# Reordering of scalar, vector and tensor engine work around the key-sum, query and output phases of a group-norm linear-attention kernel, with finer semaphore steps

A Trainium2 kernel in raw Bass, reviewed for correctness before it was run.

## The reference

~~~python
import numpy as np
import jax
import jax.numpy as jnp
def _softmax(x, axis=-1):
    return jax.nn.softmax(x, axis=axis)
def _gelu(x):
    return jax.nn.gelu(x, approximate=True)
def _silu(x):
    return jax.nn.silu(x)
def _sigmoid(x):
    return jax.nn.sigmoid(x)
def _layernorm(x, axis=-1, eps=1e-5):
    m = jnp.mean(x, axis=axis, keepdims=True)
    v = jnp.var(x, axis=axis, keepdims=True)
    return (x - m) / jnp.sqrt(v + eps)
def _scatter_add(tgt, idx, src, axis=0):
    return tgt.at[idx].add(src)
def _segment_sum(src, seg, n):
    return jax.ops.segment_sum(src, seg, n)
kernel_name = 'mk_conv_preact_d1_conv_nchw256_8faacb'
def setup_inputs(seed: int = 0):
    np.random.seed(seed)
    _w = jnp.asarray
    def _rec_inputs():
        import jax
        import jax.numpy as jnp
        _gk = jax.random.key(seed)
        x = -0.0003929 + 0.9999 * jax.random.normal(jax.random.fold_in(_gk, 1), (16, 256, 64, 64), jnp.float32)
        return x
    x = _rec_inputs()
    def _L0_conv_setup():
        import jax, jax.numpy as jnp
        import numpy as np
        EPS = 1e-05
        BN_EPS = 1e-05
        key = jax.random.key(seed)
        ks = jax.random.split(key, 7)
        B, C, H, W = (16, 256, 64, 64)
        return {'x': jax.random.normal(ks[0], (B, C, H, W), dtype=jnp.float32), 'w_qkv': jax.random.normal(ks[1], (3 * C, C), dtype=jnp.float32) * C ** (-0.5), 'w_proj': jax.random.normal(ks[2], (C, C), dtype=jnp.float32) * C ** (-0.5), 'bn_gamma': jax.random.uniform(ks[3], (C,), dtype=jnp.float32, minval=0.5, maxval=1.5), 'bn_beta': jax.random.normal(ks[4], (C,), dtype=jnp.float32) * 0.1, 'bn_mean': jax.random.normal(ks[5], (C,), dtype=jnp.float32) * 0.1, 'bn_var': jax.random.uniform(ks[6], (C,), dtype=jnp.float32, minval=0.5, maxval=1.5)}
    _L0_conv_all = _L0_conv_setup()
    _L0_conv_in = {k: v for k, v in _L0_conv_all.items() if k in ('w_qkv', 'w_proj', 'bn_gamma', 'bn_beta', 'bn_mean', 'bn_var', )}
    del _L0_conv_all
    return {
        "x": x,
        "L0_conv_w_qkv": _L0_conv_in["w_qkv"],
        "L0_conv_w_proj": _L0_conv_in["w_proj"],
        "L0_conv_bn_gamma": _L0_conv_in["bn_gamma"],
        "L0_conv_bn_beta": _L0_conv_in["bn_beta"],
        "L0_conv_bn_mean": _L0_conv_in["bn_mean"],
        "L0_conv_bn_var": _L0_conv_in["bn_var"],
    }
def reference(x, L0_conv_w_qkv, L0_conv_w_proj, L0_conv_bn_gamma, L0_conv_bn_beta, L0_conv_bn_mean, L0_conv_bn_var):
    import jax
    import jax.numpy as jnp
    def _L0_conv_ref(x, w_qkv, w_proj, bn_gamma, bn_beta, bn_mean, bn_var):
        import jax, jax.numpy as jnp
        import numpy as np
        EPS = 1e-05
        BN_EPS = 1e-05
        B, C, H, W = x.shape
        N = H * W
        xf = x.reshape(B, C, N)
        qkv = jnp.einsum('oc,bcn->bon', w_qkv, xf)
        qkv = qkv.reshape(B, C, 3, N).transpose(0, 3, 1, 2)
        q = jax.nn.relu(qkv[..., 0])
        k = jax.nn.relu(qkv[..., 1])
        v = qkv[..., 2]
        v = jnp.concatenate([v, jnp.ones((B, N, 1), dtype=v.dtype)], axis=-1)
        kv = jnp.einsum('bnc,bnv->bcv', k, v)
        out = jnp.einsum('bnc,bcv->bnv', q, kv)
        out = out[..., :-1] / (out[..., -1:] + EPS)
        out = out.transpose(0, 2, 1)
        y = jnp.einsum('oc,bcn->bon', w_proj, out)
        scale = bn_gamma / jnp.sqrt(bn_var + BN_EPS)
        y = (y - bn_mean[:, None]) * scale[:, None] + bn_beta[:, None]
        return y.reshape(B, C, H, W)
    def _gn(v, G=32, eps=1e-5):
        B_, C_, H_, W_ = v.shape
        g = v.reshape(B_, G, C_ // G, H_, W_)
        m = jnp.mean(g, axis=(2, 3, 4), keepdims=True)
        s = jnp.var(g, axis=(2, 3, 4), keepdims=True)
        return ((g - m) / jnp.sqrt(s + eps)).reshape(v.shape)
    def _ln_c(v, eps=1e-6):
        m = jnp.mean(v, axis=1, keepdims=True)
        s = jnp.var(v, axis=1, keepdims=True)
        return (v - m) / jnp.sqrt(s + eps)
    def _ln_t(v, eps=1e-5):
        m = jnp.mean(v, axis=-1, keepdims=True)
        s = jnp.var(v, axis=-1, keepdims=True)
        return (v - m) / jnp.sqrt(s + eps)
    def _to_tokens(v):
        B_, C_, H_, W_ = v.shape
        return v.reshape(B_, C_, H_ * W_).transpose(0, 2, 1)
    def _from_tokens(t, like):
        B_, C_, H_, W_ = like.shape
        return t.transpose(0, 2, 1).reshape(B_, C_, H_, W_)
    x = x + _L0_conv_ref(_gn(x), L0_conv_w_qkv, L0_conv_w_proj, L0_conv_bn_gamma, L0_conv_bn_beta, L0_conv_bn_mean, L0_conv_bn_var)
    return x
_drawn_inputs = setup_inputs
def setup_inputs(seed=0):
    import zlib
    import numpy as np
    out = dict(_drawn_inputs(seed))
    spreads = {}
    factors = {'L0_conv_w_qkv': 3.001, 'L0_conv_w_proj': 3.057, 'L0_conv_bn_var': 3.514}
    for name, (base, spread) in spreads.items():
        noise = np.random.default_rng([zlib.crc32(name.encode()), seed]).standard_normal(out[name].shape)
        drawn = base * np.exp(spread * noise) if base else spread * noise
        out[name] = jnp.asarray(drawn.astype(out[name].dtype))
    for name, factor in factors.items():
        out[name] = (out[name] * factor).astype(out[name].dtype)
    return out
~~~

## The kernel before

This version passed the check below.

~~~python
import concourse.bass as bass
import numpy as np
from concourse import mybir
from contextlib import ExitStack
F32 = mybir.dt.float32
F16 = mybir.dt.float16
ALU = mybir.AluOpType
ACT = mybir.ActivationFunctionType
AX = mybir.AxisListType.X
P = 128
GROUPS = 32
GN_EPS = 1e-5
BN_EPS = 1e-5
ATT_EPS = 1e-5
TINY = 1e-30
def attention_program(nc, x, w_qkv, w_proj, gamma, beta, bn_mean, bn_var, out):
    B, C, HH, WW = x.shape
    N = HH * WW
    H = C // P
    PER = C // GROUPS
    CH = 512
    NCH = N // CH
    PAIR = 2 * P
    NP = N // PAIR
    KAPPA = 1.0 / (4 * N)
    C1 = C + 1
    CB = CH // P
    P1 = P + 1
    TP = P + 16
    xd = x.rearrange("b (h p) y z -> b p h (y z)", p=P)
    od = out.rearrange("b (h p) y z -> b p h (y z)", p=P)
    wqkv_d = w_qkv.rearrange("(h p j) i -> p h (j i)", p=P, j=3)
    wproj_d = w_proj.rearrange("(h p) i -> p h i", p=P)
    ctx = ExitStack()
    with ctx:
        def sb(name, shape, dt=F32):
            return ctx.enter_context(nc.sbuf_tensor(name, shape, dt))
        def sem(name):
            return ctx.enter_context(nc.semaphore(name))
        xs = sb("xs", [P, 2, H, N])
        xsp = sb("xsp", [P, 2, NCH, 2, H, CH], F16)
        xn = sb("xn", [P, 2, H, CH])
        khi = sb("khi", [P, 2, 2, C], F16)
        klo = sb("klo", [P, 2, 2, C], F16)
        xt = sb("xt", [P, NCH, 2, H, CB, TP], F16)
        work = sb("work", [P, 16 * C])
        yt = work[:, 0:8 * C].rearrange("p (s g n c) -> p s g n c", s=2, g=2, n=2)
        q_split = work[:, 8 * C:16 * C].bitcast(F16).rearrange("p (l s h c) -> p l s h c", l=2, s=2, h=H)
        qhi, qlo = q_split[:, 0], q_split[:, 1]
        w3 = work[:, 0:6 * C].rearrange("p (h c) -> p h c", h=H)
        wn = work[:, 6 * C:10 * C].rearrange("p (j h c) -> p j h c", j=2, h=H)
        wp = work[:, 10 * C:12 * C].rearrange("p (h c) -> p h c", h=H)
        wpt = work[:, 12 * C:14 * C].rearrange("p (h c) -> p h c", h=H)
        pv = work[:, 14 * C:16 * C].rearrange("p (h c) -> p h c", h=H)
        rden = sb("rden", [P, 2, 2])
        den = sb("den", [P, 2, 2])
        kx = sb("kx", [P, H, H, P1])
        kxt = sb("kxt", [P, H, C])
        mt = sb("mt", [P, H, 2, C + 2], F16)
        wqh = sb("wqh", [P, H, C], F16)
        wql = sb("wql", [P, H, C], F16)
        wkh = sb("wkh", [P, H, C], F16)
        wkl = sb("wkl", [P, H, C], F16)
        pvt = sb("pvt", [P, H, C])
        ident = sb("ident", [P, P])
        bn = sb("bn", [P, 4, H])
        rmax = sb("rmax", [P, 2, H])
        rinv = sb("rinv", [P, 2, H])
        pmax = sb("pmax", [P, H])
        pinv = sb("pinv", [P, H])
        rr = sb("rr", [P, H])
        rrm = sb("rrm", [P, 1])
        rall = sb("rall", [P, 1])
        rallc = sb("rallc", [P, 1])
        rallinv = sb("rallinv", [P, 1])
        rho = sb("rho", [P, H])
        deps = sb("deps", [P, 1])
        bs = sb("bs", [P, 8, H])
        oscale = sb("oscale", [P, H])
        obias = sb("obias", [P, H])
        bst = sb("bst", [P, H, NCH, 6])
        cst = sb("cst", [P, 32])
        cstT = sb("cstT", [P, 32])
        gsum = sb("gsum", [P, 32 // PER])
        gexp = sb("gexp", [P, 2, 32])
        gdev = sb("gdev", [P, 32])
        gsq = sb("gsq", [P, 32])
        gsum2 = sb("gsum2", [P, 32 // PER])
        gback = sb("gback", [P, 2, 32])
        gvar = sb("gvar", [P, H])
        gstd = sb("gstd", [P, H])
        nr = sb("nr", [P, 4, H])
        gmean = sb("gmean", [P, H])
        grstd = sb("grstd", [P, H])
        ps = ctx.enter_context(nc.psum_tensor("ps", [P, 8, 512], F32))
        def ps_k(slot):
            return ps[:, 4 + 2 * slot, :].rearrange("p (n c) -> p n c", n=2)
        def ps_sum(h):
            return ps[:, h, 0:H * P1].rearrange("p (g c) -> p g c", g=H)
        ps_kxt = ps[:, 4, :].rearrange("p (g c) -> p g c", g=H)
        ps_m = ps[:, 6, :].rearrange("p (h c) -> p h c", h=H)
        s_w3 = sem("s_w3")
        s_wp = sem("s_wp")
        s_w = sem("s_w")
        s_id = sem("s_id")
        s_wabs = sem("s_wabs")
        s_wt = sem("s_wt")
        s_wthi = sem("s_wthi")
        s_wtlo = sem("s_wtlo")
        s_pv = sem("s_pv")
        s_pvn = sem("s_pvn")
        s_rrm = sem("s_rrm")
        s_rall = sem("s_rall")
        s_bnv = sem("s_bnv")
        s_bnsqrt = sem("s_bnsqrt")
        s_consts = sem("s_consts")
        s_set = sem("s_set")
        s_first = [sem(f"s_first{j}") for j in range(NCH)]
        s_load = sem("s_load")
        s_store = sem("s_store")
        s_bst = sem("s_bst")
        s_stat = sem("s_stat")
        s_gvar = sem("s_gvar")
        s_gstd = sem("s_gstd")
        s_xn = sem("s_xn")
        s_xhi = sem("s_xhi")
        s_xlo = sem("s_xlo")
        s_stood = sem("s_stood")
        s_stood_v = sem("s_stood_v")
        s_xt = sem("s_xt")
        s_kx = sem("s_kx")
        s_khi = sem("s_khi")
        s_klo = sem("s_klo")
        s_sum = sem("s_sum")
        s_kx0 = sem("s_kx0")
        s_kx1 = sem("s_kx1")
        s_kxT = sem("s_kxT")
        s_kxt = sem("s_kxt")
        s_m = sem("s_m")
        s_mhi = sem("s_mhi")
        s_mlo = sem("s_mlo")
        s_mk = sem("s_mk")
        s_q = sem("s_q")
        s_qhi = sem("s_qhi")
        s_qlo = sem("s_qlo")
        s_y = sem("s_y")
        s_dsum = sem("s_dsum")
        s_rden = sem("s_rden")
        s_yt = sem("s_yt")
        s_fin = sem("s_fin")
        s_out = sem("s_out")
        s_xb = sem("s_xb")
        SMALL_LOADS = 4
        FIRST_SPLITS = ((3,), (4,), (5,), (6, 7))
        block = ctx.enter_context(nc.Block())
        @block.sync
        def _(sp):
            def load(b, slot, c0, landed=s_load):
                sp.dma_start(xs[:, slot, :, bass.ds(c0, CH)],
                             xd[b, :, :, bass.ds(c0, CH)]).then_inc(landed, 16)
            def transpose(b, j, slot):
                sp.wait_ge(s_xlo, NCH * b + j + 1)
                sp.sem_inc(s_stood, 1)
                if not isinstance(b, int) or b:
                    sp.wait_ge(s_sum, NP * b)
                    sp.sem_inc(s_stood, 1)
                if not isinstance(b, int) or b or j:
                    sp.wait_ge(s_xt, 16 * (NCH * b + j))
                    sp.sem_inc(s_stood, 1)
                sp.dma_start_transpose(xt[:, j].rearrange("p s h n c -> p (s h n) c")[:, :, 0:P],
                                       xsp[:, slot, j].rearrange("p s h c -> p (s h c)")
                                       ).then_inc(s_xt, 16)
            def store(b, j, slot):
                sp.wait_ge(s_out, 2 + H * (b * NCH + j + 1))
                sp.dma_start(od[b, :, :, bass.ds(j * CH, CH)],
                             xs[:, slot, :, bass.ds(j * CH, CH)]).then_inc(s_store, 16)
            sp.dma_start(w3[:, :, :], wqkv_d).then_inc(s_w3, 16)
            for j in range(NCH):
                load(0, 0, j * CH, s_first[j])
            for j in range(NCH):
                transpose(0, j, 0)
                if j:
                    sp.wait_ge(s_load, 16 * j)
                load(1, 1, j * CH)
            with sp.Fori(0, B - 2) as b:
                slot = b & 1
                with sp.Fori(0, NCH) as j:
                    transpose(b + 1, j, 1 - slot)
                    store(b, j, slot)
                    sp.wait_ge(s_load, 16 * (NCH * (b + 1) + j))
                    sp.sem_inc(s_stood, 1)
                    sp.wait_ge(s_store, 16 * (b * NCH + j + 1))
                    load(b + 2, slot, j * CH)
            with sp.Fori(0, NCH) as j:
                transpose(B - 1, j, (B - 1) & 1)
                store(B - 2, j, (B - 2) & 1)
            with sp.Fori(0, NCH) as j:
                store(B - 1, j, (B - 1) & 1)
            sp.wait_ge(s_store, 16 * NCH * B)
        @block.gpsimd
        def _(pool):
            nc.gpsimd.memset(ident[:, :], 0.0).then_inc(s_id, 1)
            pool.wait_ge(s_id, 1)
            nc.gpsimd.affine_select(out=ident[:, :], in_=ident[:, :], compare_op=ALU.not_equal, fill=1.0,
                                    base=0, pattern=[[-1, P]], channel_multiplier=1).then_inc(s_id, 1)
            pool.wait_ge(s_rrm, 1)
            nc.gpsimd.partition_all_reduce(rall[:, :], rrm[:, :], P, bass.bass_isa.ReduceOp.max
                                           ).then_inc(s_rall, 1)
            def split_lo(b, j, slot, buf):
                pool.wait_ge(s_xhi, b * NCH + j + 1)
                nc.gpsimd.tensor_tensor(xsp[:, slot, j, 1], xn[:, buf], xsp[:, slot, j, 0], ALU.subtract
                                        ).then_inc(s_xlo, 1)
            with pool.Fori(0, B) as b:
                with pool.Fori(0, NCH // 2) as i:
                    split_lo(b, 2 * i, b & 1, 0)
                    split_lo(b, 2 * i + 1, b & 1, 1)
        @block.scalar
        def _(act):
            act.dma_start(wp[:, :, :], wproj_d).then_inc(s_wp, 16)
            for n, v in enumerate((gamma, beta, bn_mean, bn_var)):
                act.dma_start(bn[:, n, :], v.rearrange("(h p) -> p h", p=P),
                              allow_slow_non_contiguous=True).then_inc(s_w, 16)
            for n, dst in enumerate((wqh, wkh, wpt)):
                act.wait_ge(s_wt, n + 1)
                nc.scalar.copy(dst[:, :, :], ps[:, 2 + n, :].rearrange("p (g c) -> p g c", g=H)
                               ).then_inc(s_wthi, 1)
            act.sem_inc(s_yt, 1)
            act.wait_ge(s_bnv, 1)
            nc.scalar.activation(bs[:, 1, :], bs[:, 0, :], ACT.Sqrt).then_inc(s_bnsqrt, 1)
            def group_std(b):
                act.wait_ge(s_gvar, b + 1)
                nc.scalar.activation(gstd[:, :], gvar[:, :], ACT.Sqrt).then_inc(s_gstd, 1)
            def split_hi(b, j, slot, buf):
                act.wait_ge(s_xn, b * NCH + j + 1)
                nc.scalar.copy(xsp[:, slot, j, 0], xn[:, buf]).then_inc(s_xhi, 1)
            def k_hi(b, t, slot):
                act.wait_ge(s_kx, b * NP + t + 1)
                if not isinstance(t, int) or t >= 2:
                    act.wait_ge(s_sum, b * NP + t - 1)
                nc.scalar.activation(khi[:, slot], ps_k(slot), ACT.Relu).then_inc(s_khi, 1)
            def add_bias(b, j, slot):
                act.wait_ge(s_xlo, b * NCH + j + 1)
                for h in range(H):
                    last = nc.scalar.activation(xs[:, slot, h, bass.ds(j * CH, CH)],
                                                xs[:, slot, h, bass.ds(j * CH, CH)],
                                                ACT.Identity, bias=obias[:, h:h + 1], scale=1.0)
                last.then_inc(s_xb, 1)
            def q_hi(b, j, h, slot):
                act.wait_ge(s_q, H * (b * NCH + j) + h + 1)
                nc.scalar.activation(qhi[:, slot, h, :], ps[:, 2 + h, :], ACT.Relu).then_inc(s_qhi, 1)
            def divide(b, j, g, slot):
                act.wait_ge(s_rden, 2 * (b * NCH + j) + g + 1)
                for n in range(2):
                    last = nc.scalar.activation(yt[:, slot, g, n, :], ps[:, 4 + 2 * g + n, 0:C], ACT.Copy,
                                                scale=rden[:, g, n:n + 1])
                last.then_inc(s_yt, 1)
            def image(b, prepare, first=False):
                slot, other = b & 1, 1 - (b & 1)
                for t in range(2):
                    if t:
                        k_hi(b, t, t)
                        if not first:
                            split_hi(b, NCH - 1, slot, 1)
                    if first:
                        for j in FIRST_SPLITS[t]:
                            split_hi(0, j, 0, j % 2)
                add_bias(b, 0, slot)
                if first:
                    for t in range(2, 4):
                        k_hi(b, t, t % 2)
                        for j in FIRST_SPLITS[t]:
                            split_hi(0, j, 0, j % 2)
                    add_bias(b, 1, slot)
                with act.Fori(2 if first else 1, NCH - 1) as i:
                    k_hi(b, 2 * i, 0)
                    k_hi(b, 2 * i + 1, 1)
                    add_bias(b, i, slot)
                if prepare:
                    group_std(b + 1)
                k_hi(b, NP - 2, 0)
                k_hi(b, NP - 1, 1)
                add_bias(b, NCH - 1, slot)
                act.wait_ge(s_sum, NP * (b + 1))
                nc.scalar.activation(kx[:, 0], ps_sum(0), ACT.Copy,
                                     scale=rho[:, 0:1]).then_inc(s_kx0, 1)
                q_hi(b, 0, 0, 0)
                q_hi(b, 0, 1, 0)
                q_hi(b, 1, 0, 1)
                act.wait_ge(s_m, b + 1)
                nc.scalar.copy(mt[:, :, 0, 0:C], ps_m).then_inc(s_mhi, 1)
                q_hi(b, 1, 1, 1)
                divide(b, 0, 0, 0)
                divide(b, 0, 1, 0)
                def chunk(j, odd):
                    q_hi(b, j + 1, 0, 1 - odd)
                    if prepare:
                        split_hi(b + 1, j - 1, other, 1 - odd)
                    divide(b, j, 0, odd)
                    q_hi(b, j + 1, 1, 1 - odd)
                    divide(b, j, 1, odd)
                with act.Fori(0, NCH // 2 - 1) as i:
                    chunk(2 * i + 1, 1)
                    chunk(2 * i + 2, 0)
                divide(b, NCH - 1, 0, 1)
                divide(b, NCH - 1, 1, 1)
                if prepare:
                    split_hi(b + 1, NCH - 2, other, 0)
                    k_hi(b + 1, 0, 0)
            group_std(0)
            split_hi(0, 0, 0, 0)
            split_hi(0, 1, 0, 1)
            k_hi(0, 0, 0)
            split_hi(0, 2, 0, 0)
            act.wait_ge(s_wt, 4)
            nc.scalar.copy(pvt[:, :, :], ps[:, 7, :].rearrange("p (g c) -> p g c", g=H)
                           ).then_inc(s_wthi, 1)
            act.wait_ge(s_consts, 1)
            image(0, True, first=True)
            with act.Fori(1, B - 1) as b:
                image(b, True)
            image(B - 1, False)
        @block.vector
        def _(dve):
            set_up = [0]
            def step(ins):
                set_up[0] += 1
                ins.then_inc(s_set, 1)
                dve.wait_ge(s_set, set_up[0])
            V = nc.vector
            for n in range(2):
                V.memset(xt[:, n * NCH // 2:(n + 1) * NCH // 2].rearrange("p j s h n c -> p (j s h n) c")[:, :, P:P1],
                         1.0).then_inc(s_out, 1)
            def weights_scale():
                dve.wait_ge(s_w3, 16)
                for h in range(H):
                    step(V.tensor_reduce(rmax[:, :, h], w3[:, h, 0:2 * C].rearrange("p (j i) -> p j i", j=2),
                                         AX, ALU.max, apply_absolute_value=True))
                step(V.tensor_scalar_max(rmax[:, :, :], rmax[:, :, :], TINY))
                step(V.reciprocal(rinv[:, :, :], rmax[:, :, :]))
                for j in range(2):
                    for h in range(H):
                        V.tensor_scalar(wn[:, j, h, :], w3[:, h, j * C:(j + 1) * C], rinv[:, j, h:h + 1], None,
                                        ALU.mult).then_inc(s_wabs, 1)
                step(V.tensor_tensor(rr[:, :], rmax[:, 0, :], rmax[:, 1, :], ALU.mult))
                V.tensor_reduce(rrm[:, :], rr[:, :], AX, ALU.max).then_inc(s_rrm, 1)
            def batch_variance():
                dve.wait_ge(s_w, 16 * SMALL_LOADS)
                V.tensor_scalar(bs[:, 0, :], bn[:, 3, :], BN_EPS, None, ALU.add).then_inc(s_bnv, 1)
            def split_weights():
                for n, (hi, lo) in enumerate(((wqh, wql), (wkh, wkl))):
                    dve.wait_ge(s_wthi, n + 1)
                    V.tensor_tensor(lo[:, :, :], ps[:, 2 + n, :].rearrange("p (g c) -> p g c", g=H),
                                    hi[:, :, :], ALU.subtract).then_inc(s_wtlo, 1)
            def projection():
                dve.wait_ge(s_pv, 1)
                ps_pv = ps[:, 5, :].rearrange("p (h c) -> p h c", h=H)
                step(V.tensor_reduce(pmax[:, :], ps_pv, AX, ALU.max, apply_absolute_value=True))
                step(V.tensor_scalar_max(pmax[:, :], pmax[:, :], TINY))
                step(V.reciprocal(pinv[:, :], pmax[:, :]))
                for h in range(H):
                    V.tensor_scalar(pv[:, h, :], ps_pv[:, h, :], pinv[:, h:h + 1], None,
                                    ALU.mult).then_inc(s_pvn, 1)
            def vectors():
                dve.wait_ge(s_bnsqrt, 1)
                step(V.reciprocal(bs[:, 2, :], bs[:, 1, :]))
                newton(V, step, bs[:, 2, :], bs[:, 0, :], bs[:, 3, :], bs[:, 4, :], bs[:, 5, :])
                step(V.tensor_tensor(bs[:, 6, :], bs[:, 5, :], bn[:, 0, :], ALU.mult))
                step(V.tensor_tensor(bs[:, 7, :], bs[:, 6, :], bn[:, 2, :], ALU.mult))
                step(V.tensor_tensor(obias[:, :], bn[:, 1, :], bs[:, 7, :], ALU.subtract))
                step(V.tensor_tensor(oscale[:, :], pmax[:, :], bs[:, 6, :], ALU.mult))
                dve.wait_ge(s_rall, 1)
                step(V.tensor_scalar_max(rallc[:, :], rall[:, :], TINY))
                step(V.reciprocal(rallinv[:, :], rallc[:, :]))
                step(V.tensor_scalar(rho[:, :], rr[:, :], rallinv[:, 0:1], KAPPA, ALU.mult, ALU.mult))
                V.tensor_scalar(deps[:, :], rallinv[:, :], ATT_EPS * KAPPA, None, ALU.mult).then_inc(s_consts, 1)
                dve.wait_ge(s_consts, 1)
            def channel_stats(slot, j, h):
                V.bn_stats(bst[:, h, j, :], xs[:, slot, h, bass.ds(j * CH, CH)]).then_inc(s_bst, 1)
            STAT_STEPS = 17
            def group_stats(b):
                done = [0]
                def step(ins, read_next=True):
                    done[0] += 1
                    ins.then_inc(s_stat, 1)
                    if read_next:
                        dve.wait_ge(s_stat, STAT_STEPS * b + done[0])
                def first():
                    dve.wait_ge(s_bst, H * NCH * (b + 1))
                    step(V.memset(cst[:, 2 * H:], 0.0), False)
                    for h in range(H):
                        step(V.bn_aggr(cst[:, 2 * h:2 * h + 2], bst[:, h, :, :].rearrange("p n s -> p (n s)")),
                             h == H - 1)
                    step(V.transpose(cstT[:, :], cst[:, :]))
                    groups = "p (g e) -> p g e"
                    step(V.reduce_sum(gsum[:, :], cstT[:, :].rearrange(groups, e=PER), AX))
                    step(V.tensor_scalar(gexp[:, 0, :].rearrange(groups, e=PER),
                                         gsum[:, :].unsqueeze(2).to_broadcast([P, 32 // PER, PER]),
                                         1.0 / PER, None, ALU.mult))
                def second():
                    groups = "p (g e) -> p g e"
                    step(V.tensor_tensor(gdev[:, :], cstT[:, :], gexp[:, 0, :], ALU.subtract))
                    step(V.tensor_tensor(gsq[:, :], gdev[:, :], gdev[:, :], ALU.mult))
                    step(V.reduce_sum(gsum2[:, :], gsq[:, :].rearrange(groups, e=PER), AX))
                    step(V.tensor_scalar(gexp[:, 1, :].rearrange(groups, e=PER),
                                         gsum2[:, :].unsqueeze(2).to_broadcast([P, 32 // PER, PER]),
                                         1.0 / PER, None, ALU.mult))
                    step(V.transpose(gback[:, :, :].rearrange("p s c -> p (s c)"),
                                     gexp[:, :, :].rearrange("p s c -> p (s c)")))
                    step(V.tensor_copy(gmean[:, :], gback[:, 0, 0:2 * H:2]))
                    V.scalar_tensor_tensor(gvar[:, :], gback[:, 0, 1:2 * H:2], GN_EPS, gback[:, 1, 0:2 * H:2],
                                           ALU.add, ALU.add).then_inc(s_gvar, 1)
                def third():
                    dve.wait_ge(s_gstd, b + 1)
                    step(V.reciprocal(nr[:, 0, :], gstd[:, :]))
                    newton(V, step, nr[:, 0, :], gvar[:, :], nr[:, 1, :], nr[:, 2, :], grstd[:, :])
                    assert done[0] == STAT_STEPS
                return first, second, third
            def normalise(b, j, slot, buf):
                if not isinstance(b, int) or b > 0 or not isinstance(j, int) or j >= 2:
                    dve.wait_ge(s_xlo, b * NCH + j - 1)
                    dve.sem_inc(s_stood_v, 1)
                for h in range(H):
                    last = V.tensor_scalar(xn[:, buf, h, :], xs[:, slot, h, bass.ds(j * CH, CH)],
                                           gmean[:, h:h + 1], grstd[:, h:h + 1], ALU.subtract, ALU.mult)
                last.then_inc(s_xn, 1)
            def k_lo(b, t, slot):
                dve.wait_ge(s_khi, b * NP + t + 1)
                V.scalar_tensor_tensor(klo[:, slot], ps_k(slot), 0.0, khi[:, slot],
                                       ALU.max, ALU.subtract).then_inc(s_klo, 1)
            def q_lo(b, j, h, slot):
                dve.wait_ge(s_qhi, H * (b * NCH + j) + h + 1)
                V.scalar_tensor_tensor(qlo[:, slot, h, :], ps[:, 2 + h, :], 0.0, qhi[:, slot, h, :],
                                       ALU.max, ALU.subtract).then_inc(s_qlo, 1)
            def denominators(b, j, g):
                pair = 2 * (b * NCH + j) + g
                dve.wait_ge(s_y, pair + 1)
                V.tensor_scalar(den[:, g, :], ps[:, 4 + 2 * g:6 + 2 * g, C], deps[:, 0:1], None,
                                ALU.add).then_inc(s_dsum, 1)
                dve.wait_ge(s_dsum, pair + 1)
                V.reciprocal(rden[:, g, :], den[:, g, :]).then_inc(s_rden, 1)
            def finish(b, j, slot):
                dve.wait_ge(s_fin, b * NCH + j + 1)
                for h in range(H):
                    V.scalar_tensor_tensor(xs[:, slot, h, bass.ds(j * CH, CH)], ps[:, h, :], oscale[:, h:h + 1],
                                           xs[:, slot, h, bass.ds(j * CH, CH)], ALU.mult, ALU.add
                                           ).then_inc(s_out, 1)
            def image(b, prepare, first=False):
                slot, other = b & 1, 1 - (b & 1)
                for t in range(4):
                    if t:
                        k_lo(b, t, t % 2)
                    if t == 1 and not first:
                        normalise(b, NCH - 1, slot, 1)
                    if first:
                        for j in FIRST_SPLITS[t]:
                            normalise(0, j, 0, j % 2)
                with dve.Fori(0, NCH // 2) as i:
                    for n in range(2):
                        k_lo(b, 2 * i + 4 + n, n)
                        if prepare:
                            dve.wait_ge(s_load, 16 * (NCH * b + 2 * i + n + 1))
                            dve.sem_inc(s_stood_v, 1)
                            for h in range(H):
                                channel_stats(other, 2 * i + n, h)
                stages = group_stats(b + 1) if prepare else ()
                for n in range(4):
                    k_lo(b, NP - 4 + n, n % 2)
                    if prepare and n < 3:
                        stages[n]()
                dve.wait_ge(s_sum, NP * (b + 1))
                V.tensor_scalar(kx[:, 1], ps_sum(1), rho[:, 1:2], None, ALU.mult).then_inc(s_kx1, 1)
                dve.wait_ge(s_kx0, b + 1)
                dve.wait_ge(s_kx1, b + 1)
                V.tensor_copy(mt[:, :, 0, C:C1], kx[:, :, 0, P:P1]).then_inc(s_mk, 1)
                dve.wait_ge(s_mk, b + 1)
                V.tensor_tensor(mt[:, :, 1, C:C1], kx[:, :, 0, P:P1], mt[:, :, 0, C:C1], ALU.subtract)
                q_lo(b, 0, 0, 0)
                dve.wait_ge(s_kxT, b + 1)
                V.tensor_copy(kxt[:, :, :], ps_kxt).then_inc(s_kxt, 1)
                q_lo(b, 0, 1, 0)
                q_lo(b, 1, 0, 1)
                dve.wait_ge(s_mhi, b + 1)
                V.tensor_tensor(mt[:, :, 1, 0:C], ps_m, mt[:, :, 0, 0:C], ALU.subtract).then_inc(s_mlo, 1)
                q_lo(b, 1, 1, 1)
                denominators(b, 0, 0)
                denominators(b, 0, 1)
                dve.wait_ge(s_xb, NCH * (b + 1))
                if prepare:
                    normalise(b + 1, 0, other, 0)
                def chunk(j, odd):
                    q_lo(b, j + 1, 0, 1 - odd)
                    denominators(b, j, 0)
                    if prepare:
                        normalise(b + 1, j, other, odd)
                    finish(b, j - 1, slot)
                    q_lo(b, j + 1, 1, 1 - odd)
                    denominators(b, j, 1)
                with dve.Fori(0, NCH // 2 - 1) as i:
                    chunk(2 * i + 1, 1)
                    chunk(2 * i + 2, 0)
                denominators(b, NCH - 1, 0)
                denominators(b, NCH - 1, 1)
                finish(b, NCH - 2, slot)
                if prepare:
                    k_lo(b + 1, 0, 0)
                finish(b, NCH - 1, slot)
            weights_scale()
            for j in range(NCH):
                dve.wait_ge(s_first[j], 16)
                for h in range(H):
                    channel_stats(0, j, h)
                if j == 0:
                    split_weights()
                if j == NCH // 2:
                    batch_variance()
            for stage in group_stats(0):
                stage()
            for j in range(2):
                normalise(0, j, 0, j % 2)
            projection()
            vectors()
            normalise(0, 2, 0, 0)
            k_lo(0, 0, 0)
            image(0, True, first=True)
            with dve.Fori(1, B - 1) as b:
                image(b, True)
            image(B - 1, False)
        @block.tensor
        def _(pe):
            T = nc.tensor
            def halves(src):
                return src.rearrange("p h (g c) -> p h g c", g=H)
            def turn(bank, src):
                dst = ps[:, bank, :].rearrange("p (g c) -> p g c", g=H)
                for g in range(H):
                    for h in range(H):
                        last = T.transpose(dst[:, g, h * P:(h + 1) * P], src[:, h, g, :], ident[:, :])
                return last
            pe.wait_ge(s_id, 2)
            pe.wait_ge(s_wabs, 2)
            turn(2, halves(wn[:, 0])).then_inc(s_wt, 1)
            pe.wait_ge(s_wabs, 4)
            turn(3, halves(wn[:, 1])).then_inc(s_wt, 1)
            pe.wait_ge(s_wp, 16)
            turn(4, halves(wp)).then_inc(s_wt, 1)
            pe.wait_ge(s_wthi, 3)
            for h in range(H):
                for g in range(H):
                    last = T.matmul(ps[:, 5, h * C:(h + 1) * C], wpt[:, g, h * P:(h + 1) * P],
                                    w3[:, g, 2 * C:3 * C], start=(g == 0), stop=(g == H - 1))
            last.then_inc(s_pv, 1)
            pe.wait_ge(s_wtlo, 2)
            def keys(b, j, slot):
                if slot == 0:
                    pe.wait_ge(s_xlo, b * NCH + j + 1)
                x_hi, x_lo = xsp[:, b & 1, j, 0], xsp[:, b & 1, j, 1]
                for n in range(2):
                    at = slice((2 * slot + n) * P, (2 * slot + n + 1) * P)
                    k_out = ps_k(slot)[:, n, :]
                    for g in range(H):
                        T.matmul(k_out, x_hi[:, g, at], wkh[:, g, :], start=(g == 0), stop=False)
                        T.matmul(k_out, x_hi[:, g, at], wkl[:, g, :], start=False, stop=False)
                        last = T.matmul(k_out, x_lo[:, g, at], wkh[:, g, :], start=False, stop=(g == H - 1))
                last.then_inc(s_kx, 1)
            def sums(b, j, slot, first=False, final=False):
                if first:
                    pe.wait_ge(s_out, 1 + H * NCH * b)
                if slot == 0:
                    pe.wait_ge(s_xt, 16 * (b * NCH + j + 1))
                pe.wait_ge(s_klo, b * NP + 2 * j + slot + 1)
                for n in range(2):
                    ones = xt[:, j, 0, :, 2 * slot + n, 0:P1]
                    lo = xt[:, j, 1, :, 2 * slot + n, 0:P]
                    for h in range(H):
                        if first and n == 0 and h == 1:
                            pe.wait_ge(s_out, 2 + H * NCH * b)
                        kh, kl = khi[:, slot, n, h * P:(h + 1) * P], klo[:, slot, n, h * P:(h + 1) * P]
                        T.matmul(ps_sum(h), kh, ones, start=(first and n == 0), stop=False)
                        T.matmul(ps_sum(h)[:, :, 0:P], kh, lo, start=False, stop=False)
                        last = T.matmul(ps_sum(h), kl, ones, start=False, stop=(final and n == 1))
                last.then_inc(s_sum, 1)
            def queries(img, j, h):
                for g in range(H):
                    hi, lo = xsp[:, img, j, 0, g], xsp[:, img, j, 1, g]
                    wh, wl = wqh[:, g, h * P:(h + 1) * P], wql[:, g, h * P:(h + 1) * P]
                    T.matmul(ps[:, 2 + h, :], wh, hi, start=(g == 0), stop=False)
                    T.matmul(ps[:, 2 + h, :], wh, lo, start=False, stop=False)
                    last = T.matmul(ps[:, 2 + h, :], wl, hi, start=False, stop=(g == H - 1))
                last.then_inc(s_q, 1)
            def outputs(b, j, g, slot):
                for n in range(2):
                    acc = ps[:, 4 + 2 * g + n, 0:C1]
                    at = slice((2 * g + n) * P, (2 * g + n + 1) * P)
                    for h in range(H):
                        mh, ml = mt[:, h, 0, 0:C1], mt[:, h, 1, 0:C1]
                        T.matmul(acc, qhi[:, slot, h, at], mh, start=(h == 0), stop=False)
                        T.matmul(acc, qhi[:, slot, h, at], ml, start=False, stop=False)
                        last = T.matmul(acc, qlo[:, slot, h, at], mh, start=False, stop=(h == H - 1))
                last.then_inc(s_y, 1)
            def turn_back(b, j, slot):
                pe.wait_ge(s_yt, 1 + 2 * (b * NCH + j + 1))
                for h in range(H):
                    for n in range(4):
                        last = T.transpose(ps[:, h, n * P:(n + 1) * P],
                                           yt[:, slot, n // 2, n % 2, h * P:(h + 1) * P], ident[:, :])
                last.then_inc(s_fin, 1)
            def image(b, last_image=False):
                img = b & 1
                keys(b, 0, 1)
                for n in range(2):
                    sums(b, 0, n, first=(n == 0))
                    keys(b, 1, n)
                with pe.Fori(1, NCH - 1) as j:
                    for n in range(2):
                        sums(b, j, n)
                        keys(b, j + 1, n)
                sums(b, NCH - 1, 0)
                sums(b, NCH - 1, 1, final=True)
                queries(img, 0, 0)
                queries(img, 0, 1)
                pe.wait_ge(s_kx0, b + 1)
                pe.wait_ge(s_kx1, b + 1)
                turn(4, kx[:, :, :, 0:P]).then_inc(s_kxT, 1)
                pe.wait_ge(s_qlo, H * (b * NCH) + 1)
                queries(img, 1, 0)
                pe.wait_ge(s_wthi, 4)
                pe.wait_ge(s_kxt, b + 1)
                for h in range(H):
                    for g in range(H):
                        last = T.matmul(ps_m[:, h, :], kxt[:, g, h * P:(h + 1) * P], pvt[:, g, :],
                                        start=(g == 0), stop=(g == H - 1))
                last.then_inc(s_m, 1)
                pe.wait_ge(s_qlo, H * (b * NCH) + 2)
                queries(img, 1, 1)
                pe.wait_ge(s_mlo, b + 1)
                pe.wait_ge(s_qlo, H * (b * NCH + 1))
                outputs(b, 0, 0, 0)
                outputs(b, 0, 1, 0)
                def chunk(j, odd):
                    pe.wait_ge(s_qlo, H * (b * NCH + j) + 1)
                    queries(img, j + 1, 0)
                    pe.wait_ge(s_qlo, H * (b * NCH + j + 1))
                    pe.wait_ge(s_yt, 2 * (b * NCH + j))
                    outputs(b, j, 0, odd)
                    pe.wait_ge(s_out, 2 + H * (b * NCH + j - 1))
                    turn_back(b, j - 1, 1 - odd)
                    queries(img, j + 1, 1)
                    outputs(b, j, 1, odd)
                with pe.Fori(0, NCH // 2 - 1) as i:
                    chunk(2 * i + 1, 1)
                    chunk(2 * i + 2, 0)
                end = b * NCH + NCH
                pe.wait_ge(s_qlo, H * end)
                pe.wait_ge(s_yt, 2 * (end - 1))
                outputs(b, NCH - 1, 0, 1)
                pe.wait_ge(s_yt, 1 + 2 * (end - 1))
                outputs(b, NCH - 1, 1, 1)
                pe.wait_ge(s_out, 2 + H * (end - 2))
                turn_back(b, NCH - 2, 0)
                if not last_image:
                    pe.wait_ge(s_yt, 2 * NCH * (b + 1))
                    keys(b + 1, 0, 0)
                pe.wait_ge(s_out, 2 + H * (b * NCH + NCH - 1))
                turn_back(b, NCH - 1, 1)
            keys(0, 0, 0)
            pe.wait_ge(s_pvn, 2)
            turn(7, halves(pv)).then_inc(s_wt, 1)
            with pe.Fori(0, B - 1) as b:
                image(b)
            image(B - 1, last_image=True)
def newton(V, step, r, v, t1, t2, res):
    step(V.tensor_tensor(t1, r, r, ALU.mult))
    step(V.tensor_tensor(t2, t1, v, ALU.mult))
    step(V.tensor_scalar(t1, t2, -0.5, 1.5, ALU.mult, ALU.add))
    step(V.tensor_tensor(res, r, t1, ALU.mult))
_INS = ["x", "L0_conv_w_qkv", "L0_conv_w_proj", "L0_conv_bn_gamma", "L0_conv_bn_beta", "L0_conv_bn_mean",
        "L0_conv_bn_var"]
def kernel(**inputs):
    import concourse.bacc as bacc
    from concourse.bass_utils import run_bass_kernel_spmd
    nc = bacc.Bacc("TRN2", target_bir_lowering=False, num_devices=1)
    arrays, args = {}, []
    for name in _INS:
        a = np.ascontiguousarray(inputs[name])
        arrays[f"in_{name}"] = a
        args.append(nc.dram_tensor(f"in_{name}", a.shape, mybir.dt.from_np(a.dtype), kind="ExternalInput").ap())
    out = nc.dram_tensor("out_0", arrays["in_x"].shape, F32, kind="ExternalOutput").ap()
    attention_program(nc, *args, out)
    r = run_bass_kernel_spmd(nc, [arrays], core_ids=[0])
    return r.results[0]["out_0"]
~~~

## The change

The change shortens the stalls where each image moves from summing keys to producing outputs. The first query product is issued before the last key sum, and bias additions and first-image splits move off the critical path. The combined matrix is handed from TensorE to ScalarE and VectorE one channel half at a time, so that splitting it into float16 parts starts sooner. In the output loop, turning back and finishing a chunk move behind the next outputs, and the turn-back waits for its target bank one half at a time.

~~~diff
--- before.py
+++ after.py
@@ -150,9 +150,9 @@
         s_fin = sem("s_fin")
         s_out = sem("s_out")
         s_xb = sem("s_xb")
         SMALL_LOADS = 4
-        FIRST_SPLITS = ((3,), (4,), (5,), (6, 7))
+        FIRST_SPLITS = ((3,), (4,), (5,), (6,), (7,))
         block = ctx.enter_context(nc.Block())
         @block.sync
         def _(sp):
             def load(b, slot, c0, landed=s_load):
@@ -255,40 +255,45 @@
                                                 scale=rden[:, g, n:n + 1])
                 last.then_inc(s_yt, 1)
             def image(b, prepare, first=False):
                 slot, other = b & 1, 1 - (b & 1)
-                for t in range(2):
-                    if t:
-                        k_hi(b, t, t)
-                        if not first:
-                            split_hi(b, NCH - 1, slot, 1)
-                    if first:
-                        for j in FIRST_SPLITS[t]:
+                if first:
+                    for t, chunks in enumerate(FIRST_SPLITS):
+                        if t:
+                            k_hi(b, t, t % 2)
+                        for j in chunks:
                             split_hi(0, j, 0, j % 2)
-                add_bias(b, 0, slot)
-                if first:
-                    for t in range(2, 4):
-                        k_hi(b, t, t % 2)
-                        for j in FIRST_SPLITS[t]:
-                            split_hi(0, j, 0, j % 2)
+                    add_bias(b, 0, slot)
+                    k_hi(b, 5, 1)
                     add_bias(b, 1, slot)
-                with act.Fori(2 if first else 1, NCH - 1) as i:
+                else:
+                    k_hi(b, 1, 1)
+                    k_hi(b, 2, 0)
+                    split_hi(b, NCH - 1, slot, 1)
+                    add_bias(b, 0, slot)
+                    k_hi(b, 3, 1)
+                    add_bias(b, 1, slot)
+                late = 1 if first else 0
+                with act.Fori(2 + late, NCH - 1) as i:
                     k_hi(b, 2 * i, 0)
                     k_hi(b, 2 * i + 1, 1)
-                    add_bias(b, i, slot)
+                    add_bias(b, i - late, slot)
                 if prepare:
                     group_std(b + 1)
                 k_hi(b, NP - 2, 0)
+                if first:
+                    add_bias(b, NCH - 2, slot)
                 k_hi(b, NP - 1, 1)
-                add_bias(b, NCH - 1, slot)
+                q_hi(b, 0, 0, 0)
                 act.wait_ge(s_sum, NP * (b + 1))
                 nc.scalar.activation(kx[:, 0], ps_sum(0), ACT.Copy,
                                      scale=rho[:, 0:1]).then_inc(s_kx0, 1)
-                q_hi(b, 0, 0, 0)
                 q_hi(b, 0, 1, 0)
+                add_bias(b, NCH - 1, slot)
                 q_hi(b, 1, 0, 1)
-                act.wait_ge(s_m, b + 1)
-                nc.scalar.copy(mt[:, :, 0, 0:C], ps_m).then_inc(s_mhi, 1)
+                for h in range(H):
+                    act.wait_ge(s_m, H * b + h + 1)
+                    nc.scalar.copy(mt[:, h, 0, 0:C], ps_m[:, h]).then_inc(s_mhi, 1)
                 q_hi(b, 1, 1, 1)
                 divide(b, 0, 0, 0)
                 divide(b, 0, 1, 0)
                 def chunk(j, odd):
@@ -451,9 +456,9 @@
                         k_lo(b, t, t % 2)
                     if t == 1 and not first:
                         normalise(b, NCH - 1, slot, 1)
                     if first:
-                        for j in FIRST_SPLITS[t]:
+                        for j in FIRST_SPLITS[t] + (FIRST_SPLITS[t + 1] if t == 3 else ()):
                             normalise(0, j, 0, j % 2)
                 with dve.Fori(0, NCH // 2) as i:
                     for n in range(2):
                         k_lo(b, 2 * i + 4 + n, n)
@@ -466,22 +471,24 @@
                 for n in range(4):
                     k_lo(b, NP - 4 + n, n % 2)
                     if prepare and n < 3:
                         stages[n]()
+                q_lo(b, 0, 0, 0)
                 dve.wait_ge(s_sum, NP * (b + 1))
                 V.tensor_scalar(kx[:, 1], ps_sum(1), rho[:, 1:2], None, ALU.mult).then_inc(s_kx1, 1)
                 dve.wait_ge(s_kx0, b + 1)
                 dve.wait_ge(s_kx1, b + 1)
                 V.tensor_copy(mt[:, :, 0, C:C1], kx[:, :, 0, P:P1]).then_inc(s_mk, 1)
                 dve.wait_ge(s_mk, b + 1)
                 V.tensor_tensor(mt[:, :, 1, C:C1], kx[:, :, 0, P:P1], mt[:, :, 0, C:C1], ALU.subtract)
-                q_lo(b, 0, 0, 0)
                 dve.wait_ge(s_kxT, b + 1)
                 V.tensor_copy(kxt[:, :, :], ps_kxt).then_inc(s_kxt, 1)
                 q_lo(b, 0, 1, 0)
                 q_lo(b, 1, 0, 1)
-                dve.wait_ge(s_mhi, b + 1)
-                V.tensor_tensor(mt[:, :, 1, 0:C], ps_m, mt[:, :, 0, 0:C], ALU.subtract).then_inc(s_mlo, 1)
+                for h in range(H):
+                    dve.wait_ge(s_mhi, H * b + h + 1)
+                    V.tensor_tensor(mt[:, h, 1, 0:C], ps_m[:, h], mt[:, h, 0, 0:C], ALU.subtract
+                                    ).then_inc(s_mlo, 1)
                 q_lo(b, 1, 1, 1)
                 denominators(b, 0, 0)
                 denominators(b, 0, 1)
                 dve.wait_ge(s_xb, NCH * (b + 1))
@@ -491,11 +498,11 @@
                     q_lo(b, j + 1, 0, 1 - odd)
                     denominators(b, j, 0)
                     if prepare:
                         normalise(b + 1, j, other, odd)
-                    finish(b, j - 1, slot)
                     q_lo(b, j + 1, 1, 1 - odd)
                     denominators(b, j, 1)
+                    finish(b, j - 1, slot)
                 with dve.Fori(0, NCH // 2 - 1) as i:
                     chunk(2 * i + 1, 1)
                     chunk(2 * i + 2, 0)
                 denominators(b, NCH - 1, 0)
@@ -599,8 +606,9 @@
                 last.then_inc(s_y, 1)
             def turn_back(b, j, slot):
                 pe.wait_ge(s_yt, 1 + 2 * (b * NCH + j + 1))
                 for h in range(H):
+                    pe.wait_ge(s_out, 1 + h + H * (b * NCH + j))
                     for n in range(4):
                         last = T.transpose(ps[:, h, n * P:(n + 1) * P],
                                            yt[:, slot, n // 2, n % 2, h * P:(h + 1) * P], ident[:, :])
                 last.then_inc(s_fin, 1)
@@ -614,10 +622,10 @@
                     for n in range(2):
                         sums(b, j, n)
                         keys(b, j + 1, n)
                 sums(b, NCH - 1, 0)
+                queries(img, 0, 0)
                 sums(b, NCH - 1, 1, final=True)
-                queries(img, 0, 0)
                 queries(img, 0, 1)
                 pe.wait_ge(s_kx0, b + 1)
                 pe.wait_ge(s_kx1, b + 1)
                 turn(4, kx[:, :, :, 0:P]).then_inc(s_kxT, 1)
@@ -628,12 +636,12 @@
                 for h in range(H):
                     for g in range(H):
                         last = T.matmul(ps_m[:, h, :], kxt[:, g, h * P:(h + 1) * P], pvt[:, g, :],
                                         start=(g == 0), stop=(g == H - 1))
-                last.then_inc(s_m, 1)
+                    last.then_inc(s_m, 1)
                 pe.wait_ge(s_qlo, H * (b * NCH) + 2)
                 queries(img, 1, 1)
-                pe.wait_ge(s_mlo, b + 1)
+                pe.wait_ge(s_mlo, H * (b + 1))
                 pe.wait_ge(s_qlo, H * (b * NCH + 1))
                 outputs(b, 0, 0, 0)
                 outputs(b, 0, 1, 0)
                 def chunk(j, odd):
@@ -641,12 +649,12 @@
                     queries(img, j + 1, 0)
                     pe.wait_ge(s_qlo, H * (b * NCH + j + 1))
                     pe.wait_ge(s_yt, 2 * (b * NCH + j))
                     outputs(b, j, 0, odd)
-                    pe.wait_ge(s_out, 2 + H * (b * NCH + j - 1))
+                    queries(img, j + 1, 1)
+                    pe.wait_ge(s_yt, 1 + 2 * (b * NCH + j))
+                    outputs(b, j, 1, odd)
                     turn_back(b, j - 1, 1 - odd)
-                    queries(img, j + 1, 1)
-                    outputs(b, j, 1, odd)
                 with pe.Fori(0, NCH // 2 - 1) as i:
                     chunk(2 * i + 1, 1)
                     chunk(2 * i + 2, 0)
                 end = b * NCH + NCH
@@ -654,14 +662,12 @@
                 pe.wait_ge(s_yt, 2 * (end - 1))
                 outputs(b, NCH - 1, 0, 1)
                 pe.wait_ge(s_yt, 1 + 2 * (end - 1))
                 outputs(b, NCH - 1, 1, 1)
-                pe.wait_ge(s_out, 2 + H * (end - 2))
                 turn_back(b, NCH - 2, 0)
                 if not last_image:
                     pe.wait_ge(s_yt, 2 * NCH * (b + 1))
                     keys(b + 1, 0, 0)
-                pe.wait_ge(s_out, 2 + H * (b * NCH + NCH - 1))
                 turn_back(b, NCH - 1, 1)
             keys(0, 0, 0)
             pe.wait_ge(s_pvn, 2)
             turn(7, halves(pv)).then_inc(s_wt, 1)
~~~

## The check

The check is the build for the chip, then a run in the instruction-level simulator with its race detector on. The run must end, and the outputs must be finite and agree with the reference within bounds. The ways it can end:

A. it passes
B. a data race: two accesses to the same memory (SBUF, PSUM or DRAM) that nothing orders, a PSUM bank conflict among them
C. a semaphore race: a wait that different increments can meet, or an increment or clear that is not ordered with a wait and can change what the wait sees
D. deadlock or hang: instructions wait on each other for ever, whether the build finds the cycle, the simulator stops, or the run times out
E. NaN or inf turns up in an output or on the way
F. wrong values: finite, but they differ from the reference by more than the check allows
G. a read of memory that was never written or still holds another tile's data, or an access out of bounds
H. the build refuses the kernel: no space, an operand or instruction that the hardware rules do not allow, or a check of the builder such as low-precision accumulation
I. the chip stops the program with an error

## The review, before the run

Constants: B=16, H=2, C=256, NCH=8, NP=16. `ps_k` uses banks 4 and 6, `ps_sum` 0 and 1, queries 2 and 3, outputs 4 to 7, turn-back 0 and 1. `ps_kxt` is bank 4 and `ps_m` is bank 6.

**Least trusted: the split hand-over of `ps_m`.**
- `ps_m = ps[:, 6, :].rearrange("p (h c) -> p h c", h=H)` puts both halves in one bank: 2 × 256 fp32 fills its 2 KiB.
- PE now runs `last.then_inc(s_m, 1)` inside the `h` loop. After h=0 it goes straight on to two matmuls into columns 256–511 of bank 6.
- ScalarE passes `act.wait_ge(s_m, H * b + h + 1)` at h=0 and reads `ps_m[:, 0]` from bank 6. Nothing orders that read against PE's h=1 writes; the next PE wait comes only after them.
- The columns are disjoint, but bank and partitions are the same. The Trainium skill's PSUM page says two engines in one bank and quadrant collide whatever columns they touch.
- A second pair follows. VectorE passes `s_mhi` at `H * b + 1` and reads `ps_m[:, 0]` while ScalarE may be reading `ps_m[:, 1]`. That page counts read against read as a collision too.
- The old code had one `s_m`, one `s_mhi` and one `s_mlo` per image, so all three engines took bank 6 in turn.
- The first occurrence is in image 0.

**The other per-half split is safe.** `turn_back` waits `s_out >= 1 + h + H*(b*NCH+j)`. `finish(b, j-1)` raises `s_out` to 2(8b+j)+1 at h=0 and 2(8b+j)+2 at h=1. Halves 0 and 1 are separate banks, so writing bank 0 while VectorE reads bank 1 is allowed. For j=0, `s_kx0` and `s_kx1` were already waited on.

**`yt` reuse.** `turn_back(j-1)` now follows `outputs(j, 1)` but still precedes `outputs(j+1, 0)`. `divide(j+1, 0)` needs that output's `s_y`, so the slot is free.

**Output banks.** `outputs(j, 1)` used to rely on the wait in `turn_back`. It now has its own `s_yt >= 1 + 2*(b*NCH + j)`, which is `divide(j-1, 1)` done. The other group's wait is unchanged.

**Early query.** `queries(img, 0, 0)` writes bank 2, while the last `sums` writes banks 0 and 1. Its earlier readers are closed by `s_qlo >= H*end`, or by `s_wtlo` for image 0. ScalarE runs `k_hi(15)` before `q_hi(0,0)`, and VectorE runs `k_lo(15)` before `q_lo(0,0)`, so no cycle forms with the last sum.

**Aliasing in `work`.** The early `qhi` slot 0 overlays `wn[:, 1]`, whose reads end before `s_wt` 2. `qlo` slot 0 overlays `wpt`, closed by `s_pv`.

**Key trips on ScalarE.**
- First image: 1–4, 5, then `Fori(3, 7)` gives 6–13, then 14 and 15. Biases are 0, 1, 2–5, 6, 7.
- Other images: 1, 2, 3, then `Fori(2, 7)` gives 4–13, then 14 and 15. Biases are 0, 1, 2–6, 7.
- Each image makes eight `s_xb` increments before VectorE's wait needs them.

**First splits.** VectorE normalises 6 and 7 after `k_lo(3)`. Chunk 7 needs only chunk 5's low part. ScalarE splits 6 after `k_hi(3)` and 7 after `k_hi(4)`, so `xn` buffers are reused in order.

**Later images.** `k_hi(b, 2)` now precedes `split_hi(b, 7)`. It needs chunk 0's transpose and chunk 1's keys, neither of which needs chunk 7.

**Counts.** `s_m`, `s_mhi` and `s_mlo` each rise by 2 per image, matching `H*b+h+1` and `H*(b+1)`. Each has one incrementing engine.

**End of image.** `turn_back(6)` needs `finish(5)` and `turn_back(7)` needs `finish(6)`. Both are earlier in VectorE's order, so no deadlock.

**Numerics and shapes.** The arithmetic is unchanged; the copies become [128, 256] halves.

Chances: A 17%, B 75%, C 2%, D 3%, E 0.5%, F 1%, G 0.5%, H 0.5%, I 0.5%.
Forecast: B

## The result

The version failed with a data race.

~~~text
PsumBankConflict: PSUM bank conflict (core 0): Activation READ(ps) and the earlier PE WRITE(ps) both use PSUM bank 6, partitions 0-31, and nothing orders them: the earlier instruction is PE instruction #430 and engine Activation is only synchronized with PE instructions through #428. Two engines may not access one 2048-byte PSUM bank within the same 32-partition quadrant at the same time, reads included and whether or not their bytes overlap (here partitions 0-127 on PE and 0-127 on Activation): the bank is one single-ported RAM per partition and the hardware does not arbitrate. On trn2 the NEFF runs to completion and NRT reports TRAINIUM_NC_ERROR_TYPE_PSUM_COLLISION (NRT_EXEC_COMPLETED_WITH_ERR, code 1004), a colliding read can return corrupted data and a colliding Activation or DVE write is mostly dropped; measured for every pairing of a PE write, an Activation read or write and a DVE read or write in one block, clean across quadrants and across banks. Order the two with a semaphore wait, or put them on different banks. (neuron-cc's scheduler fences such pairs, in a pass concourse does not run; Tile serializes the accesses to each PSUM bank.)
Prior Instruction I-2791 :  PE Matmult out=[dt.float32@ps_set+3328:[[4096, 128], [1, 256]]] in=[dt.float32@pvt_set+256:[[512, 128], [1, 256]], dt.float32@kxt_set+384:[[512, 128], [1, 128]]] start_tensor_calc=False stop_tensor_calc=True tile_size=(128, 128) tile_position=(0, 0)  update:S[s_m]++1
Current Instruction I-484 : ACT TensorCopy wait:S[s_m]>=1 out=[dt.float16@mt_set:[[1032, 128], [1, 256]]] in=[dt.float32@ps_set+3072:[[4096, 128], [1, 256]]]  update:S[s_mhi]++1
~~~

## The repair

A later version passed the same check. Against the failing version:

~~~diff
--- before.py
+++ after.py
@@ -98,7 +98,7 @@
         def ps_sum(h):
             return ps[:, h, 0:H * P1].rearrange("p (g c) -> p g c", g=H)
         ps_kxt = ps[:, 4, :].rearrange("p (g c) -> p g c", g=H)
-        ps_m = ps[:, 6, :].rearrange("p (h c) -> p h c", h=H)
+        ps_m = ps[:, 6:6 + H, 0:C]
         s_w3 = sem("s_w3")
         s_wp = sem("s_wp")
         s_w = sem("s_w")
~~~

## Why

The fault lies where a layout that was safe as a whole meets a hand-over that is now done in halves. The layout is the old line:

`ps_m = ps[:, 6, :].rearrange("p (h c) -> p h c", h=H)`

H is 2 and C is 256, so the two halves occupy columns 0–255 and 256–511 of one 512-column fp32 bank, bank 6. The change moved `last.then_inc(s_m, 1)` inside TensorE's `h` loop. ScalarE now runs `act.wait_ge(s_m, H * b + h + 1)` and then `nc.scalar.copy(mt[:, h, 0, 0:C], ps_m[:, h])`.

Order of events for b=0:
1. TensorE issues two matmuls for h=0. The second raises `s_m` to 1.
2. With no wait in between, it issues two matmuls for h=1 into the other half of bank 6. The second raises `s_m` to 2.
3. ScalarE's first wait, `s_m` ≥ 1, is met by step 1. Its copy reads half 0 of bank 6. Nothing orders that read against step 2.

The tool's message matches this.
- The ScalarE read starts at `ps_set+3072`, which is 6 × 512, so it is half 0.
- The matmul writes `ps_set+3328`, which is 256 further, so it is half 1.
- The matmul has `start_tensor_calc=False stop_tensor_calc=True`, so it is the g=1 matmul of h=1. Its operands `pvt_set+256` and `kxt_set+384` agree.
- It is PE instruction #430, while ScalarE is synchronized only through #428. That fits four consecutively numbered matmuls, with #428 the one that raises `s_m` to 1.

The bytes are disjoint, but the rule goes by bank and quadrant. The earlier version raised `s_m` once, after all four matmuls, so the read followed every write.

The repair is one line: `ps_m = ps[:, 6:6 + H, 0:C]`. Half 0 is now in bank 6 and half 1 in bank 7. All users index `ps_m[:, h]` or `ps_m[:, h, :]`, so they follow unchanged. TensorE can write bank 7 while ScalarE reads bank 6. This cures the fault, because the two accesses no longer share a bank and the overlap the change wanted is kept.

It also removes a second pair. After `dve.wait_ge(s_mhi, H * b + h + 1)` at h=0, VectorE reads half 0 while ScalarE may read half 1, and in the old layout both were in bank 6. No run shows this pair being reported, since the run stopped earlier.

Bank 7 is free at that point.
- In image 0 its earlier content, from `turn(7, halves(pv))`, has been read before `pe.wait_ge(s_wthi, 4)` passes.
- In later images, the previous image's last `turn_back` waited on `s_yt` for every `divide`, and each `divide` follows VectorE's denominator read of the same bank.
- The next write to bank 7 is `outputs(b, 0, 1, 0)`, behind `pe.wait_ge(s_mlo, H * (b + 1))`. That comes after both engines have read both halves.

The repair has no unrelated lines. The rest of the change is the same in the version that passed, so the reordered queries, biases, splits and turn-backs were not at fault under this check.

Going back to one `s_m` and one `s_mhi` increment per image, each after its `h` loop, with matching single waits downstream, should also remove both pairs and would give up the overlap; not run.

## On a chip

It can, when the two accesses overlap in time: the Trainium skill's PSUM page reports that a TensorE write and a ScalarE read of one bank and quadrant raise the collision error even at disjoint columns. The run then ends with status 1004, and the colliding read can return wrong data; near the edge of the overlap that page reports wrong data even without the error. Whether this kernel's timing makes them overlap was not run on a chip, though the h=1 matmuls follow the signalling one with no wait.

## The review in hindsight

The review was right, and named both the engines and the bank. The deciding step was turning the `rearrange` into bytes: "both halves in one bank: 2 × 256 fp32 fills its 2 KiB". It then asked what TensorE does after the new `last.then_inc(s_m, 1)`, and found "the next PE wait comes only after them". It did not stop at disjoint columns but applied the bank-and-quadrant rule.

Its statement that the first occurrence is in image 0 agrees with the `s_m` ≥ 1 wait in the message. The contrast with `turn_back`, where the two halves lie in banks 0 and 1, was also sound, and that part survived in the version that passed. The second pair it described, ScalarE against VectorE, is consistent with the code, but the run never reached a report of it. No real flaw shows in the steps that led to the forecast.

## What to carry to other kernels

When one completion signal is split into several so that a consumer can start early, work out which PSUM bank each piece occupies. A signal per piece does not by itself order the accesses to pieces in one bank and quadrant: the producer's next write can collide with the consumer's read even at disjoint columns, and two readers on different engines can collide as well. One cure is to give each piece its own bank, after checking who last used that bank and who uses it next; another is to order each such pair with a semaphore wait, for example by keeping one signal after the last write and checking that readers on different engines are ordered with each other.
